# A change to a kernel

A Trainium2 kernel in raw Bass. Each change is traced through the code before it is run; then its result is given, and at the end why.

## The inputs

From the reference program:

~~~python
kernel_name = 'mk_flamingo_gated_d1_seqx_r2_4f3292'
~~~

The reference program's inputs, by name, type and shape:

~~~text
x: float32 [4, 1024, 1024]
ctx_2048: float32 [4, 1024, 1024]
g_xattn: float32 [1]
g_ffn: float32 [1]
L0_xattn_w: float32 [1024]
L0_xattn_u: float32 [1024]
L0_ffn_W0: float32 [4096, 1024]
L0_ffn_bias0: float32 [4096]
L0_ffn_W1: float32 [1024, 4096]
L0_ffn_bias1: float32 [1024]
~~~

## The kernel

This version passes the check below.

~~~python
from contextlib import ExitStack
import numpy as np
import concourse.bass as bass
from concourse import mybir
ALU = mybir.AluOpType
ACT = mybir.ActivationFunctionType
F32 = mybir.dt.float32
F16 = mybir.dt.float16
P = 128
B, L, H, N = 4, 1024, 1024, 4096
CB = H // P
TILES = L // P
HALF = 512
HT = HALF // P
UNITS = 2 * CB
NB = N // P
Q = 4
STEPS = NB // Q
GROUPS1 = 2 * NB
GROUPS = GROUPS1 + 2 * CB
SLOTS = 4 * NB
BANKS = 3
RING1, RING2 = 5, 3
EPS = 1e-5
W_SCALE = 1024.0
U_MAX = 88.0
SEED = 1e-30
UNIT_SLOT = {}
LN1_SLOT = {}
LN2_SLOT = {}
def place_front():
    for i, k in enumerate((5, 6, 9, 12, 14, 17, 20, 22)):
        UNIT_SLOT[CB + i] = k
    for i, k in enumerate((37, 38, 41, 44, 46, 49, 52, 54, 64, 65, 68, 71, 73, 76, 79, 81)):
        UNIT_SLOT[UNITS + i] = k
    for i in range(HT):
        LN1_SLOT[HT + i] = 1 + i
        LN1_SLOT[2 * HT + i] = 33 + i
        LN1_SLOT[3 * HT + i] = 60 + i
        LN2_SLOT[HT + i] = (27 + i, 29 + i)
    for i in range(TILES):
        LN2_SLOT[TILES + i] = (88 + 2 * i, 90 + 2 * i)
    for i in range(HT):
        LN1_SLOT[2 * TILES + i] = 107 + i
    for b in (1, 2):
        at, n, T = SLOTS * b, UNITS * (b + 1), TILES * (b + 1)
        for i, k in enumerate((1, 4, 8, 12, 16, 20, 24, 28, 37, 40, 44, 48, 52, 56, 60, 64)):
            UNIT_SLOT[n + i] = at + k
        for i in range(HT):
            LN1_SLOT[T + HT + i] = at + 33 + i
            if b + 2 < B:
                LN1_SLOT[T + TILES + i] = at + 119 + i
        for i in range(TILES):
            LN2_SLOT[T + i] = (at + 72 + 6 * i, at + 75 + 6 * i)
place_front()
UNITS_AT = {k: [n for n in UNIT_SLOT if UNIT_SLOT[n] == k] for k in set(UNIT_SLOT.values())}
LN1_AT = {k: T for T, k in LN1_SLOT.items()}
X2T_AT = {k[0]: T for T, k in LN2_SLOT.items()}
X2_AT = {k[1]: T for T, k in LN2_SLOT.items()}
def group_of(b, k):
    if k < GROUPS1:
        return GROUPS * b + k
    return GROUPS * b + GROUPS1 + (k - GROUPS1) // Q if k % Q == Q - 1 else None
def ring_slot(g):
    if g < NB:
        return g % RING1, g // RING1
    slot = (g - NB) % RING2
    return slot, (g - NB) // RING2 + len(range(slot, NB, RING1))
def build(nc, x, xT, vT, g_xattn, g_ffn, w, u, wrow, w0, bias0, w1, bias1, out):
    x2_dram = nc.dram_tensor("x2_dram", (B, CB, P, 2, HALF), F32).ap()
    x2_view = x2_dram.rearrange("b (h c) p u t -> b c u p h t", h=2)
    parts_dram = nc.dram_tensor("parts_dram", (2 * STEPS, P, 2 * Q * 1024), F16).ap()
    with ExitStack() as ctx:
        def sb(name, shape, dt=F32):
            return ctx.enter_context(nc.sbuf_tensor(name, shape, dt))
        def ps(name, shape, dt=F32):
            return ctx.enter_context(nc.psum_tensor(name, shape, dt))
        def sem(name):
            return ctx.enter_context(nc.semaphore(name))
        def sems(name, n=2):
            return [sem(f"{name}{i}") for i in range(n)]
        ident, ident16 = sb("ident", [P, P]), sb("ident16", [P, P], F16)
        gates, tg = sb("gates", [P, 2]), sb("tg", [P, 2])
        power, negt = sb("power", [P, 1]), sb("negt", [P, TILES])
        w_u, wn, decay = sb("w_u", [P, 2, CB]), sb("wn", [P, CB]), sb("decay", [P, CB])
        wp, uu, bonus, shift = sb("wp", [P, CB]), sb("uu", [P, CB]), sb("bonus", [P, CB]), sb("shift", [P, CB])
        grow = sb("grow", [P, H])
        b0, b1 = sb("b0", [P, NB]), sb("b1", [P, CB])
        xin = sb("xin", [P, HT, H])
        stats, mv, rstd = sb("stats", [P, 2, 2, 6]), sb("mv", [P, 2, 2, 2]), sb("rstd", [P, 2, 2, 2])
        xh = sb("xh", [P, H], F16)
        V = sb("V", [P, 2, HALF])
        S = sb("S", [P, 2, 2, HALF + 1])
        state = sb("state", [P, UNITS, 2])
        X2 = sb("X2", [P, UNITS, HALF])
        XT = sb("XT", [P, CB, L], F16)
        DT = sb("DT", [P, NB, L], F16)
        stage = sb("stage", [P, RING2, 1024])
        W = sb("W", [P, 2, 2, Q, 1024], F16)
        e16 = sb("e16", [P, 2, HALF], F16)
        xo = sb("xo", [P, 2, L])
        ring = [stage[:, i, :] for i in range(RING2)] + [xo[:, i, :] for i in range(2)]
        acc = [ps(f"acc{i}", [P, HALF]) for i in range(BANKS)]
        front = [ps(f"front{i}", [P, 2, HALF]) for i in range(2)]
        back = ps("back", [P, CB, P], F16)
        s_const, s_pool0, s_dve0, s_act0 = (sem(f"s_{n}") for n in ("const", "pool0", "dve0", "act0"))
        x_landed, v_landed, xT_landed = sems("x_landed", HT), sems("v_landed"), sems("xT_landed", 4)
        x2_stored, xo_landed, out_stored = sems("x2_stored"), sems("xo_landed"), sems("out_stored")
        wst_landed, w_landed, w_stored = sems("wst_landed", RING1), sems("w_landed"), sems("w_stored")
        bn_done, mv_done, ve_done, rstd_done = (sems(n) for n in ("bn_done", "mv_done", "ve_done", "rstd_done"))
        xn_done, xn_ready, xh_ready = sem("xn_done"), sem("xn_ready"), sem("xh_ready")
        kt_done, e_ready, y_done, x2_done = (sem(n) for n in ("kt_done", "e_ready", "y_done", "x2_done"))
        seeded, ev_done, q_done, p_done, den_done, num_done, rec_done, begun, saved = (
            sem(n) for n in ("seeded", "ev_done", "q_done", "p_done", "den_done", "num_done", "rec_done", "begun",
                             "saved"))
        x2t_done, xt_done, xt_copied = sem("x2t_done"), sem("xt_done"), sem("xt_copied")
        hi_done, ws_done, lo_done = sem("hi_done"), sem("ws_done"), sem("lo_done")
        mm_done, acc_drained, out_added = sem("mm_done"), sem("acc_drained"), sem("out_added")
        block = ctx.enter_context(nc.Block())
        def unit_banks(n):
            if n < CB and n % 3 == 2:
                return acc[0][:, :], acc[1][:, :]
            pair = front[n % 3 if n < CB else n % 2]
            return pair[:, 0, :], pair[:, 1, :]
        def last_stage_of(b):
            return GROUPS * (b + 1)
        @block.sync
        def _(sp):
            def load_x(T):
                half, slot = T // HT, T % HT
                if half:
                    sp.wait_ge(kt_done, CB * half)
                sp.dma_start(xin[:, slot, :], x[T]).then_inc(x_landed[slot], 16)
            def load_v(n):
                if n >= 2:
                    sp.wait_ge(ev_done, n - 1)
                sp.dma_start(V[:, n % 2, :], vT[n // UNITS, n % UNITS]).then_inc(v_landed[n % 2], 16)
            def load_xT(n):
                b, i = divmod(n, UNITS)
                if n >= 4:
                    sp.wait_ge(x2_done, n - 3)
                if b:
                    sp.wait_ge(x2t_done, TILES * (b - 1) + HT * (i // CB + 1))
                    sp.wait_ge(x2_stored[(b - 1) % 2], 16 * CB * ((b - 1) // 2 + 1))
                sp.dma_start(X2[:, i, :], xT[b, i]).then_inc(xT_landed[n % 4], 16)
            def store_x2(n):
                b, i = divmod(n, UNITS)
                sp.wait_ge(x2_done, n + 1)
                sp.dma_start(x2_dram[b, i // 2], X2[:, i - 1:i + 1, :]).then_inc(x2_stored[b % 2], 16)
            def load_piece(g):
                slot, n = ring_slot(g)
                if n:
                    sp.wait_ge(lo_done, NB if g < NB + RING2 and g >= NB else g - (RING1 if g < NB else RING2) + 1)
                src = w0[g] if g < NB else w1[g - NB]
                sp.dma_start(ring[slot], src).then_inc(wst_landed[slot], 16)
            def store_piece(g):
                s = g // Q
                sp.wait_ge(lo_done, g + 1)
                sp.dma_start(parts_dram[s].rearrange("p (a q n) -> p a q n", a=2, q=Q)[:, :, g % Q, :],
                             W[:, s % 2, :, g % Q, :]).then_inc(w_stored[s % 2], 16)
            def load_parts(s, groups):
                sp.wait_ge(mm_done, groups)
                sp.dma_start(W[:, s % 2, :, :, :].rearrange("p a q n -> p (a q n)"), parts_dram[s])\
                    .then_inc(w_landed[s % 2], 16)
            def load_xo(b, s):
                if b or s >= 2:
                    sp.wait_ge(out_stored[s % 2], 16 * (HT * b + s // 2))
                sp.wait_ge(x2_stored[b % 2], 16 * CB * (b // 2 + 1))
                if b == 0 and s < 2:
                    sp.wait_ge(lo_done, NB)
                sp.dma_start(xo[:, s % 2, :].rearrange("p (h t) -> p h t", h=2), x2_view[b, s // 2, s % 2])\
                    .then_inc(xo_landed[s % 2], 16)
            def store_out(b, s):
                sp.wait_ge(out_added, 2 * CB * b + 2 * (s + 1))
                sp.dma_start(out[b, s], xo[:, s % 2, :]).then_inc(out_stored[s % 2], 16)
            for T in range(HT):
                load_x(T)
            load_v(0)
            load_v(1)
            for n in range(4):
                load_xT(n)
            for g in range(RING1):
                load_piece(g)
            for n in range(CB):
                load_v(n + 2)
                if n < 4:
                    for g in (2 * n, 2 * n + 1):
                        store_piece(g)
                        load_piece(g + RING1)
                load_xT(n + 4)
                if n % 2:
                    store_x2(n)
                if n == 5:
                    for T in range(HT, 2 * HT):
                        load_x(T)
            for b in range(B):
                for k in range(SLOTS):
                    K = SLOTS * b + k
                    if b == 0:
                        if 1 <= k <= NB - 2 * Q:
                            store_piece(k - 1 + 2 * Q)
                            if k - 1 + 2 * Q + RING1 < NB:
                                load_piece(k - 1 + 2 * Q + RING1)
                        if k == NB - Q:
                            sp.wait_ge(w_stored[0], 16 * NB // 2)
                            load_parts(0, NB - Q)
                            sp.wait_ge(w_stored[1], 16 * NB // 2)
                        if NB <= k < 2 * NB - Q and k % Q == 0:
                            load_parts((k - NB) // Q + 1, k)
                        if k == NB + 2 * Q:
                            for g in range(NB, NB + RING2):
                                load_piece(g)
                        g = None
                        if GROUPS1 - Q < k <= GROUPS1:
                            g = NB + k - GROUPS1 + Q - 1
                        elif GROUPS1 < k <= SLOTS - 2 * Q and (k - GROUPS1 - 1) % (2 * Q) < Q:
                            g = NB + Q * ((k - GROUPS1 - 1) // (2 * Q) + 1) + (k - GROUPS1 - 1) % (2 * Q)
                        if g is not None:
                            if g + RING2 < 2 * NB:
                                load_piece(g + RING2)
                            store_piece(g)
                        if k == SLOTS - 2 * Q:
                            sp.wait_ge(w_stored[0], 16 * NB)
                            sp.wait_ge(w_stored[1], 16 * NB)
                            load_parts(0, group_of(0, k - 1) + 1)
                    elif k % (2 * Q) == 0 and not (b == B - 1 and k == SLOTS - 2 * Q):
                        load_parts((k // (2 * Q) + 1) % (2 * STEPS),
                                   GROUPS * b if k == 0 else group_of(b, k - 1) + 1)
                    for n in UNITS_AT.get(K, ()):
                        if n + 2 < UNITS * B:
                            load_v(n + 2)
                        if n % UNITS < UNITS - 4:
                            load_xT(n + 4)
                        if n % 2 == 0 and n % UNITS and n > CB:
                            store_x2(n - 1)
                        if n % CB == CB - 1 and (n + 1) // CB < 2 * B:
                            for T in range((n + 1) // CB * HT, ((n + 1) // CB + 1) * HT):
                                load_x(T)
                    for n in UNITS_AT.get(K - 4, ()):
                        if n % UNITS == UNITS - 1:
                            store_x2(n)
                    for n in UNITS_AT.get(K + 3, ()):
                        if n % UNITS == 0:
                            for i in range(4):
                                load_xT(n + i)
                    if k >= GROUPS1 - 2 and (k + 2) % (2 * Q) == 0 and k + 2 < SLOTS:
                        load_xo(b, (k + 2 - GROUPS1) // (2 * Q))
                    if k >= GROUPS1 + 2 * Q and k % (2 * Q) == 2:
                        store_out(b, (k - GROUPS1) // (2 * Q) - 1)
                    if b and k == 2:
                        store_out(b - 1, STEPS - 1)
            store_out(B - 1, STEPS - 1)
            for slot in range(2):
                sp.wait_ge(out_stored[slot], 16 * HT * B)
        @block.gpsimd
        def _(pool):
            nc.gpsimd.memset(ident[:, :], 0.0).then_inc(s_pool0, 1)
            nc.gpsimd.memset(power[:, :], -0.5).then_inc(s_pool0, 1)
            nc.gpsimd.iota(negt[:, :], [[-P, TILES]], base=0, channel_multiplier=-1,
                           allow_small_or_imprecise_dtypes=True).then_inc(s_pool0, 1)
            nc.gpsimd.memset(state[:, 0:CB, :], SEED).then_inc(s_pool0, 1)
            pool.wait_ge(s_pool0, 4)
            nc.gpsimd.affine_select(out=ident[:, :], in_=ident[:, :], compare_op=ALU.not_equal, fill=1.0,
                                    base=0, pattern=[[-1, P]], channel_multiplier=1).then_inc(s_pool0, 1)
            pool.wait_ge(s_pool0, 5)
            nc.gpsimd.tensor_copy(ident16[:, :], ident[:, :]).then_inc(s_pool0, 1)
            def rstd_of(i, T):
                pool.wait_ge(ve_done[i], T + 1)
                nc.gpsimd.tensor_tensor(rstd[:, i, T % 2, 1:2], rstd[:, i, T % 2, 0:1], power[:, :], ALU.pow)\
                    .then_inc(rstd_done[i], 1)
            def residual(n):
                pool.wait_ge(y_done, n + 1)
                pool.wait_ge(xT_landed[n % 4], 16 * (n // 4 + 1))
                slot = X2[:, n % UNITS, :]
                nc.gpsimd.tensor_tensor(slot, slot, S[:, n % 2, 1, 0:HALF], ALU.add).then_inc(x2_done, 1)
            def lo_piece(g):
                pool.wait_ge(ws_done, g + 1)
                nc.gpsimd.tensor_tensor(W[:, (g // Q) % 2, 1, g % Q, :], ring[ring_slot(g)[0]],
                                        W[:, (g // Q) % 2, 0, g % Q, :], ALU.subtract).then_inc(lo_done, 1)
            for T in range(HT):
                rstd_of(0, T)
            for n in range(CB):
                if n < 4:
                    lo_piece(2 * n)
                residual(n)
                if n < 4:
                    lo_piece(2 * n + 1)
            for T in range(HT):
                rstd_of(1, T)
            for b in range(B):
                for k in range(SLOTS):
                    K = SLOTS * b + k
                    if K + 1 in LN1_AT:
                        rstd_of(0, LN1_AT[K + 1])
                    if K in X2T_AT:
                        rstd_of(1, X2T_AT[K])
                    for n in UNITS_AT.get(K - 3, ()):
                        residual(n)
                    if b == 0 and 1 <= k <= NB - 2 * Q:
                        lo_piece(k - 1 + 2 * Q)
                    if b == 0 and GROUPS1 - Q <= k < GROUPS1:
                        lo_piece(NB + k - GROUPS1 + Q)
                    if b == 0 and GROUPS1 <= k < SLOTS - 2 * Q and k % (2 * Q) < Q:
                        lo_piece(NB + Q * ((k - GROUPS1) // (2 * Q) + 1) + k % Q)
        @block.scalar
        def _(act):
            for to, src in ((grow[:, :], wrow), (w_u[:, 0, :], w), (w_u[:, 1, :], u), (gates[:, 0:1], g_xattn),
                            (gates[:, 1:2], g_ffn), (b0[:, :], bias0), (b1[:, :], bias1)):
                act.dma_start(to, src).then_inc(s_const, 16)
            act.wait_ge(s_const, 16 * 7)
            act.wait_ge(s_dve0, 3)
            nc.scalar.activation(tg[:, :], gates[:, :], ACT.Tanh).then_inc(s_act0, 1)
            nc.scalar.activation(decay[:, :], wn[:, :], ACT.Exp).then_inc(s_act0, 1)
            act.wait_ge(s_dve0, 5)
            nc.scalar.activation(bonus[:, :], uu[:, :], ACT.Exp).then_inc(s_act0, 1)
            def exps(n):
                act.wait_ge(kt_done, n + 1)
                if n == 0:
                    act.wait_ge(s_dve0, 6)
                bank = unit_banks(n)[0]
                nc.scalar.activation(bank, bank, ACT.Exp, bias=shift[:, n % CB:n % CB + 1]).then_inc(e_ready, 1)
            def copy_xt(T):
                act.wait_ge(xt_done, T + 1)
                tile = T % TILES
                nc.scalar.activation(XT[:, :, P * tile:P * (tile + 1)], back[:, :, :], ACT.Copy)\
                    .then_inc(xt_copied, 1)
            def hi_piece(g):
                s = g // Q
                slot, n = ring_slot(g)
                act.wait_ge(wst_landed[slot], 16 * (n + 1))
                if 2 <= s < STEPS:
                    act.wait_ge(mm_done, g - 2 * Q + 1)
                elif s >= STEPS:
                    v = s - STEPS
                    act.wait_ge(mm_done, GROUPS1 - Q * (2 - v) + Q if v < 2 else GROUPS1 + 2 * (v - 1))
                if g % Q == 0 and s >= 2:
                    act.wait_ge(w_stored[s % 2], 16 * Q * (s // 2))
                nc.scalar.activation(W[:, s % 2, 0, g % Q, :], ring[slot], ACT.Copy, scale=W_SCALE)\
                    .then_inc(hi_done, 1)
                act.wait_ge(hi_done, g + 1)
                nc.scalar.activation(ring[slot], ring[slot], ACT.Copy, scale=W_SCALE).then_inc(ws_done, 1)
            def gelu(b, k):
                m = GROUPS * b + k
                half, nb = divmod(k, NB) if b == 0 else (k % 2, k // 2)
                act.wait_ge(mm_done, m + 1)
                nc.scalar.activation(DT[:, nb, HALF * half:HALF * (half + 1)], acc[m % BANKS][:, :], ACT.Gelu,
                                     bias=b0[:, nb:nb + 1], scale=1.0 / W_SCALE).then_inc(acc_drained, 1)
            def round_e(b, g):
                m = GROUPS * b + GROUPS1 + g
                act.wait_ge(mm_done, m + 1)
                if b or g >= 2:
                    act.wait_ge(out_added, 2 * CB * b + g - 1)
                nc.scalar.activation(e16[:, g % 2, :], acc[m % BANKS][:, :], ACT.Identity,
                                     bias=b1[:, g // 2:g // 2 + 1], scale=1.0 / W_SCALE).then_inc(acc_drained, 1)
            for n in range(CB):
                exps(n)
                if n < 4:
                    hi_piece(2 * n)
                    hi_piece(2 * n + 1)
            for T in range(HT):
                copy_xt(T)
            for b in range(B):
                for k in range(SLOTS):
                    K = SLOTS * b + k
                    for n in UNITS_AT.get(K, ()):
                        exps(n)
                    if K in X2_AT:
                        copy_xt(X2_AT[K])
                    if k < GROUPS1:
                        gelu(b, k)
                    elif k % Q == Q - 1:
                        round_e(b, (k - GROUPS1) // Q)
                    if b == 0 and k < NB - 2 * Q:
                        hi_piece(k + 2 * Q)
                    if b == 0 and GROUPS1 - Q - 1 <= k < GROUPS1 - 1:
                        hi_piece(NB + k - GROUPS1 + Q + 1)
                    if b == 0 and GROUPS1 - 1 <= k < SLOTS - 2 * Q - 1 and (k + 1) % (2 * Q) < Q:
                        hi_piece(NB + Q * ((k + 1 - GROUPS1) // (2 * Q) + 1) + (k + 1) % Q)
        @block.vector
        def _(dve):
            def stats_of(i, T, halves, free):
                if T >= 2:
                    dve.wait_ge(free, T - 1)
                if T >= 1:
                    dve.wait_ge(mv_done[i], T)
                for h in range(2):
                    nc.vector.bn_stats(stats[:, i, h, :], halves[h]).then_inc(bn_done[i], 1)
                dve.wait_ge(bn_done[i], 2 * T + 2)
                nc.vector.bn_aggr(mv[:, i, T % 2, :], stats[:, i, :, :].rearrange("p h k -> p (h k)"))\
                    .then_inc(mv_done[i], 1)
                dve.wait_ge(mv_done[i], T + 1)
                nc.vector.tensor_scalar(rstd[:, i, T % 2, 0:1], mv[:, i, T % 2, 1:2], EPS, None, ALU.add)\
                    .then_inc(ve_done[i], 1)
            def stats_x(T):
                dve.wait_ge(x_landed[T % HT], 16 * (T // HT + 1))
                stats_of(0, T, [xin[:, T % HT, 0:HALF], xin[:, T % HT, HALF:H]], xn_done)
            def norm_x(T):
                row = xin[:, T % HT, :]
                dve.wait_ge(rstd_done[0], T + 1)
                nc.vector.tensor_scalar(row, row, mv[:, 0, T % 2, 0:1], rstd[:, 0, T % 2, 1:2],
                                        ALU.subtract, ALU.mult).then_inc(xn_done, 1)
                dve.wait_ge(xn_done, T + 1)
                if T == 0:
                    dve.wait_ge(s_dve0, 2)
                    dve.wait_ge(s_pool0, 6)
                nc.vector.scalar_tensor_tensor(row, grow[:, :], negt[:, T % TILES:T % TILES + 1], row,
                                               ALU.mult, ALU.add).then_inc(xn_ready, 1)
            def post(T):
                dve.wait_ge(x2t_done, T + 1)
                rows = front[T % 2]
                stats_of(1, T, [rows[:, 0, :], rows[:, 1, :]], xh_ready)
                dve.wait_ge(rstd_done[1], T + 1)
                if T:
                    dve.wait_ge(xt_done, T)
                nc.vector.tensor_scalar(xh[:, :], rows[:, :, :].rearrange("p h c -> p (h c)"),
                                        mv[:, 1, T % 2, 0:1], rstd[:, 1, T % 2, 1:2],
                                        ALU.subtract, ALU.mult).then_inc(xh_ready, 1)
            def unit(n):
                b, i, j, c = n // UNITS, n % UNITS, n % 2, n % CB
                E, EV = unit_banks(n)
                S_p, S_q = S[:, j, 0, :], S[:, j, 1, :]
                if n >= 2:
                    dve.wait_ge(x2_done, n - 1)
                dve.wait_ge(v_landed[j], 16 * (n // 2 + 1))
                if i < CB:
                    nc.vector.tensor_scalar(state[:, i, 0:1], V[:, j, 0:1], SEED, None, ALU.mult)\
                        .then_inc(begun, 1)
                    dve.wait_ge(begun, CB * b + i + 1)
                else:
                    dve.wait_ge(saved, CB * b + c + 1)
                nc.vector.tensor_copy(S[:, j, :, 0], state[:, i, :]).then_inc(seeded, 1)
                dve.wait_ge(e_ready, n + 1)
                nc.vector.tensor_tensor(EV, E, V[:, j, :], ALU.mult).then_inc(ev_done, 1)
                dve.wait_ge(seeded, n + 1)
                nc.vector.tensor_tensor_scan(S_q[:, 1:], decay[:, c:c + 1].to_broadcast([P, HALF]), E,
                                             S_q[:, 0:1], ALU.mult, ALU.add).then_inc(q_done, 1)
                dve.wait_ge(ev_done, n + 1)
                nc.vector.tensor_tensor_scan(S_p[:, 1:], decay[:, c:c + 1].to_broadcast([P, HALF]), EV,
                                             S_p[:, 0:1], ALU.mult, ALU.add).then_inc(p_done, 1)
                dve.wait_ge(q_done, n + 1)
                nc.vector.scalar_tensor_tensor(E, E, bonus[:, c:c + 1], S_q[:, 0:HALF], ALU.mult, ALU.add)\
                    .then_inc(den_done, 1)
                dve.wait_ge(p_done, n + 1)
                nc.vector.scalar_tensor_tensor(EV, EV, bonus[:, c:c + 1], S_p[:, 0:HALF], ALU.mult, ALU.add)\
                    .then_inc(num_done, 1)
                if i < CB:
                    nc.vector.tensor_copy(state[:, i + CB, :], S[:, j, :, HALF]).then_inc(saved, 1)
                dve.wait_ge(den_done, n + 1)
                nc.vector.reciprocal(S_q[:, 0:HALF], E).then_inc(rec_done, 1)
                dve.wait_ge(num_done, n + 1)
                dve.wait_ge(rec_done, n + 1)
                nc.vector.scalar_tensor_tensor(S_q[:, 0:HALF], EV, tg[:, 0:1], S_q[:, 0:HALF],
                                               ALU.mult, ALU.mult).then_inc(y_done, 1)
            def add_out(b, g):
                s, half = divmod(g, 2)
                dve.wait_ge(acc_drained, GROUPS * b + GROUPS1 + g + 1)
                dve.wait_ge(xo_landed[s % 2], 16 * (HT * b + s // 2 + 1))
                o = xo[:, s % 2, HALF * half:HALF * (half + 1)]
                nc.vector.scalar_tensor_tensor(o, e16[:, half, :], tg[:, 1:2], o, ALU.mult, ALU.add)\
                    .then_inc(out_added, 1)
            dve.wait_ge(s_const, 16 * 7)
            nc.vector.tensor_scalar(wp[:, :], w_u[:, 0, :], 0.0, None, ALU.max).then_inc(s_dve0, 1)
            nc.vector.tensor_scalar(grow[:, :], grow[:, :], 0.0, None, ALU.max).then_inc(s_dve0, 1)
            nc.vector.tensor_scalar(wn[:, :], w_u[:, 0, :], 0.0, None, ALU.min).then_inc(s_dve0, 1)
            dve.wait_ge(s_dve0, 3)
            nc.vector.tensor_tensor(uu[:, :], w_u[:, 1, :], wp[:, :], ALU.add).then_inc(s_dve0, 1)
            dve.wait_ge(s_dve0, 4)
            nc.vector.tensor_scalar(uu[:, :], uu[:, :], U_MAX, None, ALU.min).then_inc(s_dve0, 1)
            dve.wait_ge(s_dve0, 5)
            nc.vector.tensor_scalar(shift[:, :], uu[:, :], 0.0, -0.5, ALU.max, ALU.mult).then_inc(s_dve0, 1)
            dve.wait_ge(s_pool0, 6)
            stats_x(0)
            for T in range(HT):
                if T + 1 < HT:
                    stats_x(T + 1)
                norm_x(T)
            dve.wait_ge(s_act0, 3)
            for n in range(CB):
                unit(n)
            for T in range(HT):
                post(T)
            for b in range(B):
                for k in range(SLOTS):
                    K = SLOTS * b + k
                    if K + 1 in LN1_AT:
                        stats_x(LN1_AT[K + 1])
                    if K in LN1_AT:
                        norm_x(LN1_AT[K])
                    for n in UNITS_AT.get(K, ()):
                        unit(n)
                    if K in X2T_AT:
                        post(X2T_AT[K])
                    if k > GROUPS1 and k % Q == 1 and k >= GROUPS1 + Q:
                        add_out(b, (k - GROUPS1) // Q - 1)
                    if b and k == 1:
                        add_out(b - 1, 2 * CB - 1)
            add_out(B - 1, 2 * CB - 1)
        @block.tensor
        def _(pe):
            def transpose_piece(n, j):
                c = n % CB
                bank = unit_banks(n)[0]
                return nc.tensor.transpose(bank[:, P * j:P * (j + 1)], xin[:, j, P * c:P * (c + 1)], ident[:, :])
            def unit(n):
                b, i = divmod(n, UNITS)
                if i % CB == 0:
                    pe.wait_ge(xn_ready, TILES * b + HT * (i // CB) + HT)
                    if n:
                        pe.wait_ge(xh_ready, TILES * b if b else HT)
                pe.wait_ge(y_done, n - 1 if n >= CB else n - 2)
                for j in range(HT):
                    mm = transpose_piece(n, j)
                mm.then_inc(kt_done, 1)
            def tokens_x2(T):
                b, tile = divmod(T, TILES)
                h = tile // HT
                pe.wait_ge(x2_done, UNITS * b + CB * (h + 1))
                pe.wait_ge(y_done, UNITS * b + (UNITS if b else CB * (h + 1)))
                if T >= 2:
                    pe.wait_ge(xh_ready, T - 1)
                for c in range(CB):
                    mm = nc.tensor.transpose(front[T % 2][:, c // HT, P * (c % HT):P * (c % HT + 1)],
                                             X2[:, CB * h + c, P * (tile % HT):P * (tile % HT + 1)], ident[:, :])
                mm.then_inc(x2t_done, 1)
            def channels_x2(T):
                pe.wait_ge(xh_ready, T + 1)
                if T:
                    pe.wait_ge(xt_copied, T)
                for c in range(CB):
                    mm = nc.tensor.transpose(back[:, c, :], xh[:, P * c:P * (c + 1)], ident16[:, :])
                mm.then_inc(xt_done, 1)
            def group1(b, k):
                m = GROUPS * b + k
                if b == 0:
                    half, nb = divmod(k, NB)
                    if half == 0:
                        pe.wait_ge(lo_done, nb + 1)
                    elif nb % Q == 0:
                        pe.wait_ge(w_landed[(nb // Q) % 2], 16 * (nb // Q // 2 + 1))
                else:
                    nb, half = divmod(k, 2)
                    if k % (2 * Q) == 0:
                        pe.wait_ge(w_landed[(nb // Q) % 2], 16 * (Q + CB * (b - 1) + nb // Q // 2 + 1))
                if m >= BANKS:
                    pe.wait_ge(acc_drained, m - BANKS + 1)
                for c in range(CB):
                    for part in range(2):
                        mm = nc.tensor.matmul(acc[m % BANKS][:, :], W[:, (nb // Q) % 2, part, nb % Q, P * c:P * (c + 1)],
                                              XT[:, c, HALF * half:HALF * (half + 1)],
                                              start=(c == 0 and part == 0), stop=(c == CB - 1 and part == 1))
                mm.then_inc(mm_done, 1)
            def quarter2(b, k):
                g, q = divmod(k - GROUPS1, Q)
                s, half = divmod(g, 2)
                m = GROUPS * b + GROUPS1 + g
                if b == 0 and half == 0:
                    pe.wait_ge(lo_done, NB + Q * s + q + 1)
                if b and half == 0 and q == 0:
                    pe.wait_ge(w_landed[s % 2], 16 * (Q + CB * (b - 1) + Q + s // 2 + 1))
                if q == 0:
                    pe.wait_ge(acc_drained, m - BANKS + 1)
                if g == 0 and q == Q - 1:
                    pe.wait_ge(acc_drained, GROUPS * b + GROUPS1)
                for c in range(CB):
                    nb = CB * q + c
                    for part in range(2):
                        mm = nc.tensor.matmul(acc[m % BANKS][:, :], W[:, s % 2, part, q, P * c:P * (c + 1)],
                                              DT[:, nb, HALF * half:HALF * (half + 1)],
                                              start=(nb == 0 and part == 0), stop=(nb == NB - 1 and part == 1))
                if q == Q - 1:
                    mm.then_inc(mm_done, 1)
            pe.wait_ge(s_pool0, 6)
            for j in range(HT):
                pe.wait_ge(xn_ready, j + 1)
                for n in range(3):
                    mm = transpose_piece(n, j)
                    if j == HT - 1:
                        mm.then_inc(kt_done, 1)
            for n in range(3, CB):
                unit(n)
            for T in range(HT):
                tokens_x2(T)
                if T:
                    channels_x2(T - 1)
            channels_x2(HT - 1)
            for b in range(B):
                for k in range(SLOTS):
                    K = SLOTS * b + k
                    for n in UNITS_AT.get(K, ()):
                        unit(n)
                    if K in X2_AT:
                        channels_x2(X2_AT[K])
                    if K in X2T_AT:
                        tokens_x2(X2T_AT[K])
                    if k == 0:
                        pe.wait_ge(xt_copied, TILES * (b + 1) if b else HT)
                    if b == 0 and k == NB:
                        pe.wait_ge(xt_copied, TILES)
                    if k < GROUPS1:
                        group1(b, k)
                    else:
                        quarter2(b, k)
def kernel(x, ctx_2048, g_xattn, g_ffn, L0_xattn_w, L0_xattn_u, L0_ffn_W0, L0_ffn_bias0, L0_ffn_W1,
           L0_ffn_bias1):
    import concourse.bacc as bacc
    from concourse.bass_utils import run_bass_kernel_spmd
    def blocks(v, n):
        return np.asarray(v).reshape(n, P).T
    def units(v):
        return np.asarray(v).reshape(B, 2, HALF, CB, P).transpose(0, 1, 3, 4, 2).reshape(B, UNITS, P, HALF)
    arrays = {
        "x": np.asarray(x).reshape(B * TILES, P, H),
        "xT": units(x),
        "vT": units(ctx_2048),
        "g_xattn": np.broadcast_to(np.asarray(g_xattn).reshape(1, 1), (P, 1)),
        "g_ffn": np.broadcast_to(np.asarray(g_ffn).reshape(1, 1), (P, 1)),
        "w": blocks(L0_xattn_w, CB),
        "u": blocks(L0_xattn_u, CB),
        "wrow": np.broadcast_to(np.asarray(L0_xattn_w).reshape(1, H), (P, H)),
        "w0": np.asarray(L0_ffn_W0).reshape(NB, P, CB, P).transpose(0, 3, 2, 1).reshape(NB, P, 1024),
        "bias0": blocks(L0_ffn_bias0, NB),
        "w1": np.asarray(L0_ffn_W1).reshape(CB, P, Q, CB, P).transpose(0, 2, 4, 3, 1).reshape(NB, P, 1024),
        "bias1": blocks(L0_ffn_bias1, CB),
    }
    arrays = {n: np.ascontiguousarray(a) for n, a in arrays.items()}
    nc = bacc.Bacc("TRN2", target_bir_lowering=False, num_devices=1)
    args = {n: nc.dram_tensor(f"{n}_in", a.shape, mybir.dt.from_np(a.dtype), kind="ExternalInput").ap()
            for n, a in arrays.items()}
    out = nc.dram_tensor("out", (B, CB, P, L), F32, kind="ExternalOutput").ap()
    build(nc, **args, out=out)
    r = run_bass_kernel_spmd(nc, [{f"{n}_in": a for n, a in arrays.items()}], core_ids=[0])
    return r.results[0]["out"].reshape(B, H, L).transpose(0, 2, 1)
~~~

## The check

Each version is built for the chip and then run in the instruction-level simulator with its race detector on. The run must end, and the outputs must be finite and agree with the reference within bounds. A version can fail by a data race, a semaphore race, a deadlock, NaN or inf, wrong values, a read of memory that it has not written, or a refusal by the build. The simulator fills memory that was never written with NaN and refuses most reads of bytes that still belong to an earlier tile. The race detector takes semaphore waits and drains, with what follows from them, as order. Queue order serves between TensorE's matmuls and transposes, except in the row-tile case below; on another engine it does not order a compute instruction's write after an earlier compute instruction's read, whatever the distance. It also counts as data races, when nothing orders them, two engines on one PSUM bank and 32-partition quadrant, reads included; two matmuls from different row tiles of one tiling mode into one bank and quadrant; and two Pool instructions in which different Q7 cores both read or both write the same 16 partitions, the cores being counted from each operand's start partition. A wait on an engine's compute instruction covers its earlier compute instructions. Most reads of SBUF or PSUM bytes last written under another tensor's name are refused, padding included.

## Change 1, to the kernel above

~~~diff
--- before.py
+++ after.py
@@ -124,6 +124,9 @@
             return pair[:, 0, :], pair[:, 1, :]
         def last_stage_of(b):
             return GROUPS * (b + 1)
+        def parts_to_w(engine, s):
+            engine.dma_start(W[:, s % 2, :, :, :].rearrange("p a q n -> p (a q n)"), parts_dram[s])\
+                .then_inc(w_landed[s % 2], 16)
         @block.sync
         def _(sp):
             def load_x(T):
@@ -160,8 +163,7 @@
                              W[:, s % 2, :, g % Q, :]).then_inc(w_stored[s % 2], 16)
             def load_parts(s, groups):
                 sp.wait_ge(mm_done, groups)
-                sp.dma_start(W[:, s % 2, :, :, :].rearrange("p a q n -> p (a q n)"), parts_dram[s])\
-                    .then_inc(w_landed[s % 2], 16)
+                parts_to_w(sp, s)
             def load_xo(b, s):
                 if b or s >= 2:
                     sp.wait_ge(out_stored[s % 2], 16 * (HT * b + s // 2))
@@ -205,8 +207,6 @@
                             sp.wait_ge(w_stored[0], 16 * NB // 2)
                             load_parts(0, NB - Q)
                             sp.wait_ge(w_stored[1], 16 * NB // 2)
-                        if NB <= k < 2 * NB - Q and k % Q == 0:
-                            load_parts((k - NB) // Q + 1, k)
                         if k == NB + 2 * Q:
                             for g in range(NB, NB + RING2):
                                 load_piece(g)
@@ -223,9 +223,6 @@
                             sp.wait_ge(w_stored[0], 16 * NB)
                             sp.wait_ge(w_stored[1], 16 * NB)
                             load_parts(0, group_of(0, k - 1) + 1)
-                    elif k % (2 * Q) == 0 and not (b == B - 1 and k == SLOTS - 2 * Q):
-                        load_parts((k // (2 * Q) + 1) % (2 * STEPS),
-                                   GROUPS * b if k == 0 else group_of(b, k - 1) + 1)
                     for n in UNITS_AT.get(K, ()):
                         if n + 2 < UNITS * B:
                             load_v(n + 2)
@@ -324,6 +321,9 @@
                 tile = T % TILES
                 nc.scalar.activation(XT[:, :, P * tile:P * (tile + 1)], back[:, :, :], ACT.Copy)\
                     .then_inc(xt_copied, 1)
+            def load_parts(s, groups):
+                act.wait_ge(mm_done, groups)
+                parts_to_w(act, s)
             def hi_piece(g):
                 s = g // Q
                 slot, n = ring_slot(g)
@@ -362,6 +362,14 @@
             for b in range(B):
                 for k in range(SLOTS):
                     K = SLOTS * b + k
+                    if (b, k) in ((0, NB), (1, 0)):
+                        for slot in range(2):
+                            act.wait_ge(w_stored[slot], 16 * NB // 2 if b == 0 else 16 * NB)
+                    if b == 0 and NB <= k < 2 * NB - Q and k % Q == 0:
+                        load_parts((k - NB) // Q + 1, k)
+                    if b and k % (2 * Q) == 0 and not (b == B - 1 and k == SLOTS - 2 * Q):
+                        load_parts((k // (2 * Q) + 1) % (2 * STEPS),
+                                   GROUPS * b if k == 0 else group_of(b, k - 1) + 1)
                     for n in UNITS_AT.get(K, ()):
                         exps(n)
                     if K in X2_AT:
~~~

### Trace

1. The diff, hunk by hunk.
 - New helper `parts_to_w(engine, s)`: a DMA from `parts_dram[s]` to W half `s % 2`, `w_landed[s % 2]` +16.
 - SP's `load_parts` now calls it with `sp`.
 - SP loses the b = 0 loads of steps 1..7 (k = 32, 36, ..., 56).
 - SP loses the `elif` loads for b >= 1.
 - ACT gains its own `load_parts`, which waits on `mm_done`.
 - The ACT loop gains `w_stored` waits at (0, NB) and (1, 0), and the removed loads at the top of each slot. SP keeps `load_parts(0, ...)` at b = 0, k = 28 and k = 120.

2. Names and legality. `W`, `parts_dram` and `w_landed` exist before the helper is defined. ACT already issues DMAs (the constants), and the Trainium skill's DMA page names SP and ACT as the HWDGE queues for plain copies. Shape and dtype of the copy are unchanged, F16 to F16, so there is no cast. The build has nothing new to object to.

3. Is `parts_dram` written before ACT reads it? `store_piece` runs on SP and adds 16 to `w_stored[s % 2]`. The first 32 pieces give 16 per half, 256 each. At (0, 32) ACT waits for `16 * NB // 2` = 256 on both halves, then reads steps 1..7. All 64 pieces give 32 per half, 512 each; at (1, 0) ACT waits for `16 * NB` = 512 on both. The first read of a step >= 8 is at (1, 56), with `56 // 8 + 1` = 8, after that wait. In b = 2 and 3 the order persists on the ACT queue. Both waits ask for a full total, so an early partial count does not satisfy them.

4. Can later stores contribute to the 256? The next store into half 0 is g = 32, which waits `lo_done` >= 33. That needs `hi_piece(32)`, issued by ACT at k = 59, after the wait at k = 32. So the increments are ordered behind the wait.

5. Does ACT's DMA overwrite a W half still in use, in b = 0? The load at k = 32 of step 1 goes to half 1, last used by groups 28..31; `mm_done` >= 32 covers them. The writers of that half (ACT's hi, Pool's lo) precede `lo_done`, and group 31 waited `lo_done` >= 32. This matters because a DMA issued from ACT is not held by ACT's earlier activations; here the chain through PE supplies the order. The stores that read half 1 are covered by `w_stored[1]` >= 256. At k = 36, step 2 goes to half 0: `mm_done` >= 36 covers groups 32..35, which read SP's step 0. At k = 56, step 7 goes to half 1, and `mm_done` >= 56 covers groups 52..55 of step 5.

6. Next question: `hi_piece` of second-layer pieces against ACT's DMAs in flight. Step 8 writes half 0 after `mm_done` >= 64 - 8 + 4 = 60; group 56 waited `w_landed[0]` >= 64, so step 6 has landed and been consumed. Step 9 waits `mm_done` >= 64; group 60 waited `w_landed[1]` >= 64. Neither can overlap a landing DMA.

7. The same for b >= 1. (1, 0): step 1 to half 1, `mm_done` >= 80; groups 78 and 79 (s = 7, half 1) are finished, and the stores were waited for. (1, 8): step 2 to half 0, `mm_done` >= `group_of(1, 7) + 1` = 88, so the groups on step 0 are finished. (1, 64): step 9 to half 1, `mm_done` >= 144, so step 7's groups 136..143 are finished. (1, 120): step 0 to half 0, `group_of(1, 119)` = 80 + 64 + 13 = 157, wait 158; the s = 6 quarters are finished. For b = 3 the last load is k = 112, step 15.

8. `w_landed` is now incremented from two queues: can a wait be met by the wrong increment? Half 0 receives SP step 0 (16), ACT steps 2, 4, 6 (32, 48, 64), SP step 0 again (80), then ACT steps.
 - ACT's step 2 waits `mm_done` >= 36, and group 32 waited `w_landed[0]` >= 16.
 - SP's second step 0 waits `mm_done` >= `group_of(0, 119) + 1` = 78, after group 56 consumed 64.
 - ACT's step 2 in b = 1 waits 88, after group 80 consumed 80.
 
 Each increment starts only after PE passed the wait for the previous one. Half 1 receives only ACT loads, with the same chain: (1, 8) waits `16 * (4 + 0 + 0 + 1)` = 80, the fifth load. For layer two in b = 1, s = 0 waits 16 * 9; half 0 by then has 5 + steps 2, 4, 6 + step 8 = 9. The counts agree.

9. Can ACT block and close a cycle? `load_parts` at slot k waits for groups through k - 1, and `gelu(b, k - 1)` or `round_e` in slot k - 1 already waited for exactly those. At k = 0 of b = 1, `round_e(0, 15)` waited 80. So the `mm_done` waits add no blocking. The 256 wait needs SP stores up to g = 31, issued at SP slot 24. SP's work before that needs units at slots up to 22, whose exps ACT issued before slot 32. The 512 wait needs the store of g = 63 at SP slot 116. Before it lies `load_xo` at k = 110 (s = 6), which needs `store_out` s = 4 at k = 106, hence add_outs and `round_e`s of earlier slots; all of b = 0 on ACT precedes (1, 0). PE needs ACT's (1, 0) load only at (1, 8); in b = 0 it needs k = 32's load at 36. There is no loop.

10. SP loses the `mm_done` waits that went with the removed loads. Does another SP action depend on that throttle?
 - `load_v` has `ev_done`.
 - `load_xT` has `x2_done`, `x2t_done` and `x2_stored`.
 - `load_x` has `kt_done`, after the transposes and the DVE writes they waited for.
 - `load_piece` has `lo_done`; `store_piece` and `store_x2` wait on their producers.
 - `load_xo` has `out_stored`, `x2_stored` and, for the first two, `lo_done` >= 32 because xo doubled as ring slots 3 and 4.
 - `store_out` has `out_added`.
 
 Each carries its own guard. Their landing semaphores are safe as well: a load reusing `v_landed`, `xT_landed`, `x_landed` or `xo_landed` waits for a consumer that already passed the earlier value.

11. Values: the step indices and thresholds are those of the removed lines, so PE reads the same weights.

12. Weighing. The riskiest new access is ACT's DMA into a W half that ACT, Pool, PE and SP's stores also touch; `act.wait_ge(mm_done, groups)` closes it together with the two `w_stored` waits. The second risk, two queues on `w_landed[0]`, is closed by PE's waits ahead of each `mm_done`. No fault was found; the version should pass.

Verdict before the run: it passes the check (chance of passing: 90 in 100).

### Result

The version passed the check. It also gave the right result on a Trainium2 chip.

## Why change 1 passed

A near version failed with a data race:

~~~text
RaceCondition: Single-core race (core 0)
WRITE(W) without proper synchronization with prior op READ(W) that updates w_stored1 to 208, but this WRITE only waited on w_stored1 >= 192. Both are SDMA packets (numbered per (queue, engine) ring, over the whole run, in the order their producers registered them): prior is packets on HWDGE queue of SP (qSPDynamicHW) engines 0,1,2,3,4,5,6,7,8,9,10,11,12,13,14,15 (#108 on engine 0); current is packets on HWDGE queue of Activation (qActDynamicHW) engines 0,1,2,3,4,5,6,7,8,9,10,11,12,13,14,15 (#7 on engine 0): different DMA queues, and nothing but a waited semaphore orders packets across queues.  [cut]
[cut]
~~~

From that version to this one:

~~~diff
--- before.py
+++ after.py
@@ -363,4 +363,7 @@
                 for k in range(SLOTS):
                     K = SLOTS * b + k
+                    if (b, k) in ((0, NB), (1, 0)):
+                        for slot in range(2):
+                            act.wait_ge(w_stored[slot], 16 * NB // 2 if b == 0 else 16 * NB)
                     if b == 0 and NB <= k < 2 * NB - Q and k % Q == 0:
                         load_parts((k - NB) // Q + 1, k)
~~~

The weak place is the first load now issued from ACT. At (0, NB) `load_parts((k - NB) // Q + 1, k)` copies step 1 into W half 1, while SP's `store_piece` DMAs of step 7 (pieces 28 to 31) may still be reading that half. `mm_done` >= 32 shows that PE has finished with it, but says nothing about the stores. SP's remaining `sp.wait_ge(w_stored[1], 16 * NB // 2)` holds back only SP.

The added `act.wait_ge(w_stored[slot], 16 * NB // 2 if b == 0 else 16 * NB)` closes this: 256 is all 16 stores of each half, so half 1 has been read out and steps 1 to 7 are in `parts_dram`.

The near version lacks just these lines. Its message fits that load: ACT had waited only for 192, which is `hi_piece`'s `16 * Q * (s // 2)` at s = 7, while the thirteenth store of half 1, piece 28, takes `w_stored1` to 208. ACT's packet #7, counted from 0, follows its seven constant loads.

The message gives the deciding rule: only a waited semaphore orders packets on different DMA queues. The Trainium skill's DMA page agrees that a dependent DMA needs the earlier one's full completion count. In the original, both DMAs were on SP, with SP's 256 wait between them. Removing only the (1, 0) wait was not run.

The trace in hindsight. Step 5 decided it: the stores reading half 1 "are covered by `w_stored[1]` >= 256". Step 3 supplies the count, 16 stores of 16 per half, and the same wait for the DRAM contents. The near version's run confirms that `mm_done` alone was not enough at the first load. The pass settles, for the checker, step 8's doubt about two queues on `w_landed[0]` and step 9's about a cycle through ACT. The chip's right result is one observation of its own. No step rested on left-out lines.

To carry over. When DMA loads move from one issuing queue to another, list every semaphore wait on the old queue that stood before them, including those written beside other loads, and check that the new queue waits for the full count of the stores that still read the destination or fill the source.
